# A change to a kernel

A Trainium2 kernel in raw Bass. Each change is traced through the code before it is run; then its result is given, and at the end why.

## The inputs

From the reference program:

~~~python
kernel_name = 'mk_seq_postln_d1_jaxref_r4_f3a9bd'
_drawn_inputs = setup_inputs
def setup_inputs(seed: int=0):
    np.random.seed(seed)
    _w = jnp.asarray
    def _L0_attn_setup():
        import jax, jax.numpy as jnp
        import numpy as np
        B, L, D = (2, 512, 256)
        H = 16
        DH = D // H
        def rope_tables(seq_len, dim):
            inv_freq = 1.0 / 10000.0 ** (jnp.arange(0, dim, 2, dtype=jnp.float32) / dim)
            t = jnp.arange(seq_len, dtype=jnp.float32)
            freqs = jnp.outer(t, inv_freq)
            emb = jnp.concatenate([freqs, freqs], -1)
            return (jnp.cos(emb), jnp.sin(emb))
        def rotate_half(x):
            x1, x2 = (x[..., :x.shape[-1] // 2], x[..., x.shape[-1] // 2:])
            return jnp.concatenate([-x2, x1], axis=-1)
        key = jax.random.key(seed)
        k1, k2, k3 = jax.random.split(key, 3)
        x = jax.random.normal(k1, (B, L, D), dtype=jnp.float32)
        Wqkv = jax.random.normal(k2, (D, 3 * D), dtype=jnp.float32) / np.sqrt(D)
        Wo = jax.random.normal(k3, (D, D), dtype=jnp.float32) / np.sqrt(D)
        return {'x': x, 'Wqkv': Wqkv, 'Wo': Wo}
    _L0_attn_in = _L0_attn_setup()
    def _L0_ffn_setup():
        import jax, jax.numpy as jnp
        import numpy as np
        D, H, O, E, TOPK = (256, 1024, 256, 8, 2)
        B, S = (4, 256)
        key = jax.random.key(seed)
        ks = jax.random.split(key, 12)
        std = 0.02
        return {'hidden_states': jax.random.normal(ks[0], (B, S, D), dtype=jnp.float32), 'norm_weight': jnp.ones((D,), dtype=jnp.float32), 'router_w': jax.random.normal(ks[1], (E, D), dtype=jnp.float32) * std, 'sw1': jax.random.normal(ks[2], (D, H), dtype=jnp.float32) * (1.0 / np.sqrt(D)), 'sb1': jnp.zeros((H,), dtype=jnp.float32), 'sw2': jax.random.normal(ks[3], (H, O), dtype=jnp.float32) * (1.0 / np.sqrt(H)), 'sb2': jnp.zeros((O,), dtype=jnp.float32), 'ew1': jax.random.normal(ks[4], (E, D, H), dtype=jnp.float32) * (1.0 / np.sqrt(D)), 'eb1': jnp.zeros((E, H), dtype=jnp.float32), 'ew2': jax.random.normal(ks[5], (E, H, O), dtype=jnp.float32) * (1.0 / np.sqrt(H)), 'eb2': jnp.zeros((E, O), dtype=jnp.float32)}
    _L0_ffn_in = _L0_ffn_setup()
    _d = {'L0_attn_x': _L0_attn_in['x'], 'L0_attn_Wqkv': _L0_attn_in['Wqkv'], 'L0_attn_Wo': _L0_attn_in['Wo'], 'L0_ffn_norm_weight': _L0_ffn_in['norm_weight'], 'L0_ffn_router_w': _L0_ffn_in['router_w'], 'L0_ffn_sw1': _L0_ffn_in['sw1'], 'L0_ffn_sb1': _L0_ffn_in['sb1'], 'L0_ffn_sw2': _L0_ffn_in['sw2'], 'L0_ffn_sb2': _L0_ffn_in['sb2'], 'L0_ffn_ew1': _L0_ffn_in['ew1'], 'L0_ffn_eb1': _L0_ffn_in['eb1'], 'L0_ffn_ew2': _L0_ffn_in['ew2'], 'L0_ffn_eb2': _L0_ffn_in['eb2']}
    _x0 = _d['L0_attn_x']
    _d['L0_attn_x'] = jax.random.normal(jax.random.fold_in(jax.random.key(seed), 1), (8, 512, 256), dtype=_x0.dtype)
    del _x0
    return _d
def setup_inputs(seed=0):
    import zlib
    import numpy as np
    out = dict(_drawn_inputs(seed))
    spreads = {'L0_ffn_norm_weight': (1.0, 0.2),
     'L0_ffn_sb1': (0.0, 0.1),
     'L0_ffn_sb2': (0.0, 0.1),
     'L0_ffn_eb1': (0.0, 0.1),
     'L0_ffn_eb2': (0.0, 0.1)}
    factors = {}
    for name, (base, spread) in spreads.items():
        noise = np.random.default_rng([zlib.crc32(name.encode()), seed]).standard_normal(out[name].shape)
        drawn = base * np.exp(spread * noise) if base else spread * noise
        out[name] = jnp.asarray(drawn.astype(out[name].dtype))
    for name, factor in factors.items():
        out[name] = (out[name] * factor).astype(out[name].dtype)
    return out
~~~

## The kernel

This version passes the check below. Parts that the changes do not touch are left out, as marked.

~~~python
from contextlib import ExitStack
import concourse.bass as bass
from concourse import mybir
import numpy as np
F32 = mybir.dt.float32
F32R = mybir.dt.float32r
BF16 = mybir.dt.bfloat16
U32 = mybir.dt.uint32
I32 = mybir.dt.int32
ALU = mybir.AluOpType
ACT = mybir.ActivationFunctionType
AX_X = mybir.AxisListType.X
# ... lines 13 to 28 stand in the diff
    B = T // L
    NT = L // P
    DC = D // P
    G = 4
    HG = H // G
    U = G * NT
    NG = B * HG
# ... lines 36 to 52 left out
    assert NT == HG and NG % BODY == 0 and U == 16
# ... lines 54 to 71 stand in the diff
        prob = a.sb("prob", [P, PR, L], F32)
# ... lines 73 to 90 left out
        s_w = a.sem("w_loaded")
# ... lines 92 to 94 left out
        s_xh, s_xl = a.sem("x_hi"), a.sem("x_lo")
        s_const = a.sem("constants")
# ... lines 97 to 105 left out
        s_onrm = a.sem("o_normed")
# ... lines 107 to 132 left out
        def groups(eng, period, after_loop=None, passes=PASSES):
# ... lines 134 to 146 left out
        def heads_of(t):
# ... lines 148 to 154 stand in the diff
            out_seq = attn_out.rearrange("(b t p) d -> b p t d", t=NT, p=P)
            sp.dma_start(w[:, :, :], Wqkv.rearrange("(c p) n -> p c n", p=P)).then_inc(s_w, 16)
            sp.dma_start(xt[:, 0, :, :], x_seq[0]).then_inc(s_x[0], 16)
            sp.dma_start(cos[:, :, :], rope_cos).then_inc(s_tab, 16)
            sp.dma_start(sin[:, :, :], rope_sin).then_inc(s_tab, 16)
            sp.dma_start(xt[:, 1, :, :], x_seq[1]).then_inc(s_x[1], 16)
# ... lines 161 to 182 left out
            def period(p, it):
# ... lines 184 to 187 left out
                if valid(p + 1, NG):
                    place_max(p + 1, it)
# ... lines 190 to 195 stand in the diff
                        norm.load_attention(sp, attn_out, b)
            sp.wait_ge(s_init, 8)
# ... lines 198 to 203 stand in the diff
                lambda: pool.memset(ident[:, :], 0.0),
                lambda: pool.affine_select(out=ident[:, :], in_=ident[:, :], compare_op=ALU.not_equal, fill=1.0,
                                           base=0, pattern=[[-1, P]], channel_multiplier=1),
                lambda: pool.memset(identf[:, :], 0.0),
                lambda: pool.affine_select(out=identf[:, :], in_=identf[:, :], compare_op=ALU.not_equal, fill=1.0,
                                           base=0, pattern=[[-1, P]], channel_multiplier=1),
                lambda: pool.memset(zero, 0.0),
# ... lines 211 to 216 stand in the diff
            def x_lo(b, it):
                v = b + 1
                pool.wait_ge(s_xh, v if it is None else v + it * 2)
                pool.tensor_tensor(xl[:, b % 2], xt[:, b % 2], xh[:, b % 2].bitcast(F32), ALU.subtract).then_inc(s_xl, 1)
# ... lines 221 to 393 left out
        def _(dve):
# ... lines 395 to 472 left out
            def period(p, it):
                for u in range(U):
# ... lines 475 to 488 left out
                    if u == COPY_MAX and valid(p + 1, NG):
                        copy_max(p + 1, it)
# ... lines 491 to 522 stand in the diff
        mv = a.sb("mv", [P, 4, 2], F32)
        sd = a.sb("sd", [P, 4, 4], F32)
        ms = a.sb("ms", [P, 4, 1], F32)
        sw = [a.sb(f"sw{i}", [P, SWP, 512], F32) for i in range(2)]
        psT = [a.ps(f"psT{i}", [P, 512], F32) for i in range(2)]
# ... lines 528 to 538 stand in the diff
        s_y = a.sem("residual_added")
# ... lines 540 to 545 left out
        s_xw = a.sem("x1_weighted")
# ... lines 547 to 549 left out
# ... lines 550 to 569 stand in the diff
                        sp.dma_start(w[:, :, :].rearrange("p a b -> p (a b)").rearrange("p (c n) -> p c n", n=n),
# ... lines 571 to 592 stand in the diff
                    pool.tensor_tensor(m.sw_lo[q // SWP][:, q % SWP, :], sw[q // SWP][:, q % SWP, :],
                                       m.sw_hi[q // SWP][:, q % SWP, :].bitcast(F32), ALU.subtract).then_inc(s_swl, 1)
            pool.wait_ge(s_xw, TILES)
            pool.wait_ge(s_swl, 2 * SWP)
        SLOTS = TILES + 8
        def stages(slot, lags):
# ... lines 599 to 605 stand in the diff
                    i = turn
                    b, t = i // NT, i % NT
                    if t == 0:
                        pe.wait_ge(given.s_at[b], 16)
# ... lines 610 to 633 left out
                if route is not None:
# ... lines 635 to 638 left out
                    if i >= 2:
                        pe.wait_ge(s_lcp, i - 1)
                    for c in range(DC):
                        ins = pe.matmul(psL[i % 2][:, 0:E], m.rowsT[:, c, i * P:(i + 1) * P], rw[:, c, :],
                                        start=(c == 0), stop=(c == DC - 1))
# ... lines 644 to 650 stand in the diff
# ... lines 651 to 677 left out
                if route is not None:
                    i = route
                    act.wait_ge(s_log, i + 1)
                    act.activation(m.logits[:, i, :], psL[i % 2][:, 0:E], ACT.Copy).then_inc(s_lcp, 1)
        @block.vector
        def _(dve):
            done = [0]
            def link(ins):
# ... lines 686 to 691 stand in the diff
# ... lines 692 to 694 left out
                    dve.tensor_scalar(m.acc[:, i, :], y[:, i % 4, :], mv[:, i % 4, 0:1], sd[:, i % 4, 1:2],
                                      ALU.subtract, ALU.mult).then_inc(s_x1, 1)
# ... lines 697 to 702 left out
                if proj is not None:
                    i = proj
                    b, t = i // NT, i % NT
# ... lines 706 to 715 stand in the diff
        self.parity = k % 2
        self.n = k if it is None else k + it * 2
# ... lines 718 to 731 left out
class Shared:
    def __init__(self, a, m, first, buffers=1):
        self.m, self.first, self.buffers = m, first, buffers
        self.DC, self.D = m.rowsT.shape[1], m.acc.shape[2]
        self.HC = m.sb1.shape[1]
        self.BL = 2 * P
        self.xh = a.sb("xh", [P, 2, self.DC, self.BL], F32R)
        self.xl = a.sb("xl", [P, 2, self.DC, self.BL], F32R)
        self.h32 = a.sb("h32", [P, 4, self.BL], F32)
        self.hh = [a.sb(f"hh{i}", [P, self.HC, self.BL], F32R) for i in range(buffers)]
        self.hl = [a.sb(f"hl{i}", [P, self.HC, self.BL], F32R) for i in range(buffers)]
        self.psU = [a.ps(f"psU{i}", [P, 512], F32) for i in range(4)]
        self.psD = [a.ps(f"psD{i}", [P, 2, self.D], F32) for i in range(2)]
        self.rows_hi_ready, self.rows_lo_ready = a.sem("rows_hi"), a.sem("rows_lo")
        self.up_done = a.sem("up")
        self.relu_done = a.sem("relu")
        self.hi_ready, self.lo_ready = a.sem("hidden_hi"), a.sem("hidden_lo")
        self.down_done = a.sem("down")
        self.added = a.sem("added")
# ... lines 751 to 755 left out
    def rows_hi(self, act, n):
        n.wait(act, self.up_done, self.HC, -self.HC)
        act.activation(self.xh[:, n.parity], self.rows_of(n), ACT.Copy).then_inc(self.rows_hi_ready, 1)
    def rows_lo(self, dve, n):
        n.wait(dve, self.rows_hi_ready, 1, 1)
        dve.tensor_tensor(self.xl[:, n.parity], self.rows_of(n), self.xh[:, n.parity].bitcast(F32),
                          ALU.subtract).then_inc(self.rows_lo_ready, 1)
# ... lines 763 to 790 left out
    def down(self, pe, n, part=0, parts=1):
# ... lines 792 to 796 left out
        for step in range(part * steps, (part + 1) * steps):
# ... lines 798 to 800 left out
            ps, rows = self.psD[n.parity][:, r, :], slice(r * P, (r + 1) * P)
# ... lines 802 to 806 left out
    def add(self, dve, n):
# ... lines 808 to 814 stand in the diff
    POOLED = 2
    LOOPED = (NB - 1) // 2 * 2
    BIASED = TILES // 4
    LT = m.list_tile
# ... lines 819 to 829 stand in the diff
# ... lines 830 to 838 left out
        base = a.sb("base", [P, E], F32)
        pos = a.sb("pos", [P, TILES, E], F32)
        spot = a.sb("spot", [P, 2, TILES], F32)
        past = a.sb("past", [P, NL, E], F32)
        tef = a.sb("tef", [P, NL], F32)
# ... lines 844 to 851 stand in the diff
# ... lines 852 to 855 left out
        s_sc = [a.sem(f"rows_scattered{i}") for i in range(2)]
        s_dve = a.sem("vector_chain")
        rev = mk[:, 0:E]
# ... lines 859 to 871 stand in the diff
# ... lines 872 to 879 left out
        def _(pe):
            def do(n):
                shared.up(pe, n)
                if n.is_number(RANK_AFTER):
                    pe.wait_ge(s_both, 1)
                    pe.wait_ge(s_k, 32)
                    flat = both[:, :, :].rearrange("p t e -> p (t e)")
# ... lines 887 to 892 stand in the diff
            def do(n):
                for h in range(shared.HC):
# ... lines 895 to 900 stand in the diff
        @block.vector
        def _(dve):
# ... lines 903 to 958 left out
            def do(n):
# ... lines 960 to 969 left out
# ... lines 970 to 975 stand in the diff
            shared.rows_lo(dve, Nth(2))
            shared.add(dve, Nth(0))
# ... lines 978 to 984 left out
# ... lines 985 to 990 stand in the diff
            D = m.acc.shape[2]
            pool.memset(rows[:, :, D:], 0.0).then_inc(s_put, 1)
            pool.wait_ge(s_home, 16)
            pool.wait_ge(s_put, 1)
            per_sem = TILES // 2 * 16
            for k in range(2):
# ... lines 997 to 999 left out
                else:
                    for j in range(2):
                        pool.wait_ge(s_sc[j], per_sem)
                    pool.tensor_copy(rows[:, :, D], home[:, k, :]).then_inc(s_put, 1)
                pool.wait_ge(s_put, k + 2)
                for i in range(TILES):
                    landed = k * per_sem + 16 * (i // 2)
                    if landed:
# ... lines 1008 to 1018 stand in the diff
        self.w2 = [a.sb("w2_0", [P, HID // P, D], F32)]
        self.b1 = a.sb("b1", [P, 2, HID // P], F32)
        self.b2 = a.sb("b2", [P, 2, D], F32)
        self.s_w1 = [a.sem(f"w1_loaded{i}") for i in range(2)]
        self.s_w2 = [a.sem(f"w2_loaded{i}") for i in range(2)]
# ... lines 1024 to 1029 stand in the diff
    def load_w1(self, sp, k, e):
        src = self.sources[0]
        sp.dma_start(self.w1[k][:, :, :], src[bass.ds(e, 1)].rearrange("o (c p) h -> p (o c) h", p=P)).then_inc(self.s_w1[k], 16)
    def load_b1(self, sp, k, e):
        sp.dma_start(self.b1[:, k, :], self.sources[1][bass.ds(e, 1)].rearrange("o p h -> p (o h)")).then_inc(self.s_b1[k], 16)
    def load_w2(self, sp, k, e):
        src = self.sources[2]
# ... lines 1037 to 1047 stand in the diff
    DC, HC = D // P, HID // P
    LT = m.list_tile
    NL = m.tile_expert.shape[1]
    RT = LT // P
# ... lines 1052 to 1067 stand in the diff
        hl = a.sb("hl", [P, HC, LT], F32R)
        ys = a.sb("ys", [P, 2, RT, D], F32)
# ... lines 1070 to 1077 stand in the diff
        s_w1h, s_w1l = a.sem("w1_hi"), a.sem("w1_lo")
# ... lines 1079 to 1083 left out
        s_y = a.sem("outputs")
        s_st = [a.sem(f"stored{i}") for i in range(2)]
# ... lines 1086 to 1090 left out
        class Tile:
            def __init__(self, n, it=None, step=2):
                self.n, self.it, self.step = n, it, step
                self.k = n % 2
                self.j = n if it is None else n + it * step
            def plus(self, d):
                return Tile(self.n + d, self.it, self.step)
            def exists(self):
                return self.it is not None or 0 <= self.n < NL
            def wait(self, eng, s, per_tile, off):
                v = per_tile * self.n + off
                if self.it is None:
                    if v > 0:
                        eng.wait_ge(s, v)
                else:
                    assert v > 0
                    eng.wait_ge(s, v + self.it * (self.step * per_tile))
            def wait_pair(self, eng, s, per_use, uses):
                v = per_use * (self.n // 2 + uses)
                if self.it is None:
                    if v > 0:
                        eng.wait_ge(s[self.k], v)
# ... lines 1113 to 1122 stand in the diff
                late, out = t.plus(-1), t.plus(-3)
                if out.exists() and not (out.it is None and out.n == 0):
                    out.wait(sp, s_y, 1, -1)
                    weights.load_b2(sp, out.k, expert_of(out))
                if t.exists():
                    t.wait(sp, s_xl, 1, -1)
                    sp.dma_start(xs[:, t.k], x_tile[bass.ds(t.j, 1)].rearrange("o p r d -> p (o r) d")).then_inc(s_x[t.k], 16)
                    if not (t.it is None and t.n == 0):
                        t.wait(sp, s_w1l, WP, -WP)
                        weights.load_w1(sp, t.k, expert_of(t))
                if late.exists() and not (late.it is None and late.n == 0):
                    e = expert_of(late)
                    late.wait(sp, s_rel, HC, -HC)
                    weights.load_b1(sp, late.k, e)
                    late.wait(sp, s_w2l, WP, -WP)
                    weights.load_w2(sp, late.k, e)
# ... lines 1139 to 1146 left out
        def periods(eng, period, step=2):
# ... lines 1148 to 1150 left out
            with eng.Fori(0, passes) as it:
                for n in range(FIRST, FIRST + step):
                    period(Tile(n, it, step))
            for n in range(FIRST + passes * step, NL):
# ... lines 1155 to 1164 stand in the diff
                                   ALU.subtract).then_inc(s_w2l, 1)
            def scatter(t):
                for r in range(RT):
                    pool.indirect_dma_start(rows_y, bass.IndirectOffsetOnAxis(ap=home[:, t.n % 4, r:r + 1], axis=0),
                                            ys[:, t.k, r, :], None).then_inc(s_st[t.k], 16)
# ... lines 1170 to 1178 left out
            periods(pool, period, 4)
# ... lines 1180 to 1190 stand in the diff
                for c in range(DC):
                    for r in range(RT):
                        ins = pe.transpose(psT[:, c, r * P:(r + 1) * P], xs[:, t.k, r, c * P:(c + 1) * P], ident[:, :])
                ins.then_inc(s_tr, 1)
            def down(t, h):
# ... lines 1196 to 1200 left out
                for r in range(RT):
                    ps, rows = psD[t.k][:, r, :], slice(r * P, (r + 1) * P)
# ... lines 1203 to 1232 left out
        def _(act):
            def rows_hi(t):
                t.wait(act, s_tr, 1, 1)
                t.wait(act, s_up, HC, -HC)
                act.activation(xh[:, t.k], psT[:, :, :], ACT.Copy).then_inc(s_xh, 1)
# ... lines 1238 to 1254 left out
            def period(t):
                up, ahead = t.plus(1), t.plus(2)
                for q in range(WP):
# ... lines 1258 to 1261 left out
                    if ahead.exists():
# ... lines 1263 to 1271 stand in the diff
            def rows_lo(t):
                t.wait(dve, s_xh, 1, 1)
                t.wait_pair(dve, s_st, 16 * RT, -1)
                dve.tensor_tensor(home[:, t.n % 4, :], xs[:, t.k, :, D], spare[:, t.k, :], ALU.max)
                dve.tensor_tensor(xl[:, t.k], psT[:, :, :], xh[:, t.k].bitcast(F32), ALU.subtract).then_inc(s_xl, 1)
# ... lines 1277 to 1293 left out
            def period(t):
                was, up, ahead = t.plus(-1), t.plus(1), t.plus(2)
                for q in range(WP):
# ... lines 1297 to 1304 left out
                    if q == 1 and ahead.exists():
# ... lines 1306 to 1318 stand in the diff
    QUADS = TILES // QT
# ... lines 1320 to 1326 stand in the diff
        st = a.sb("st", [P, R, 6], F32)
# ... lines 1328 to 1336 stand in the diff
        s_nm = a.sem("mean_scaled")
        s_o = a.sem("normed")
# ... lines 1339 to 1351 stand in the diff
                    shared.hidden_lo(pool, Nth(n), h)
                    shared.hidden_lo(pool, Nth(n), h + 1)
        @block.vector
        def _(dve):
            done = [0]
            def link(ins):
# ... lines 1358 to 1364 stand in the diff
                    i, r = slot, slot % R
# ... lines 1366 to 1376 left out
                if slot >= 2:
# ... lines 1378 to 1381 left out
                    dve.scalar_tensor_tensor(sd[:, r, 2:3], mv[:, r, 0:1], -1.0, sd[:, r, 1:2], ALU.mult, ALU.mult).then_inc(s_nm, 1)
# ... lines 1383 to 1385 left out
                if h == 0 and 2 <= n <= NB + 1:
# ... lines 1387 to 1392 stand in the diff
                        shared.up(pe, Nth(n), 2 * part, 2 * part + 2)
                    if n >= 1:
# ... lines 1395 to 1402 stand in the diff
                    shared.relu(act, Nth(n), h)
# ... lines 1404 to 1410 left out
                if slot >= 3:
# ... lines 1412 to 1414 left out
                    if j >= R:
                        act.wait_ge(s_st[r], 16 * (j // R))
                    act.activation(o[:, r, :], y[:, r, :], ACT.Identity, bias=sd[:, r, 2:3], scale=sd[:, r, 1:2]).then_inc(s_o, 1)
# ... lines 1418 to 1423 stand in the diff
                for k in range(2):
                    sp.dma_start(g[:, q % RQ, k], y_quad[k, q]).then_inc(s_g[q % RQ], 16)
            for q in range(RQ):
                load(q)
            for i in range(TILES):
# ... lines 1429 to 1432 left out
                sp.dma_start(out[i * P:(i + 1) * P, :], o[:, i % R, :]).then_inc(s_st[i % R], 16)
# ... lines 1434 to 1441 stand in the diff
        self.early_blocks = EARLY_BLOCKS
        self.acc = acc
        self.rowsT = a.sb("rowsT", [P, D // P, T], F32)
        self.sw_hi = [a.sb(f"sw{i + 1}_hi", [P, D // P * HID // 512, 512], F32R) for i in range(2)]
        self.sw_lo = [a.sb(f"sw{i + 1}_lo", [P, D // P * HID // 512, 512], F32R) for i in range(2)]
        for i, cols in enumerate((HID, D)):
            for part, t in (("hi", self.sw_hi[i]), ("lo", self.sw_lo[i])):
                v = t[:, :, :].rearrange("p a b -> p (a b)").rearrange("p (c n) -> p c n", n=cols)
                if i == 0 and part == "hi":
                    self.sw1_hi = v
                elif i == 0:
                    self.sw1_lo = v
                elif part == "hi":
                    self.sw2_hi = v
                else:
                    self.sw2_lo = v
        self.sb1 = a.sb("sb1", [P, HID // P], F32)
        self.sb2 = a.sb("sb2", [P, D], F32)
        self.logits = a.sb("logits", [P, n, E], F32)
        self.gate = a.sb("gate", [P, 2, n], F32)
        self.slot = a.sb("slot", [P, 2, n], U32)
        self.tile_expert = a.sb("tile_expert", [P, lists], I32)
def layer(nc, x, xT, Wqkv, rope_cos, rope_sin, Wo, norm_w, router_wT, sw1, sb1c, sw2, sb2,
          ew1, eb1c, ew2, eb2, tri, marks, homes, out):
    T, D = x.shape
    E = ew1.shape[0]
    LT = 256
    slots = (2 * T + E * (LT - 1)) // LT * LT
    attn = nc.dram_tensor("attn_rows", (T, D), F32, kind="Internal").ap()
# ... lines 1471 to 1485 stand in the diff
    from concourse.bass_utils import run_bass_kernel_spmd
    x = np.asarray(L0_attn_x)
    B, L, D = x.shape
    T = B * L
    x2 = np.ascontiguousarray(x.reshape(T, D))
    E, _, HID = L0_ffn_ew1.shape
    DH, LT = 16, 256
# ... lines 1493 to 1498 left out
    tri = np.triu(np.ones((P, P), np.float32), 1)
    lists = (2 * T + E * (LT - 1)) // LT
    marks = np.concatenate([
        np.arange(E, 0, -1), LT * np.arange(T // LT), np.arange(lists), np.arange(T // P) > 0,
    ]).astype(np.float32)
    marks = np.ascontiguousarray(np.broadcast_to(marks, (P, marks.size)))
    homes = np.ascontiguousarray(np.arange(SPARE + 2 * T, dtype=np.float32).reshape(-1, P).T)
# ... lines 1506 to 1509 left out
        "rope_cos": by_tile(np.cos(angles)),
        "rope_sin": by_tile(np.sin(angles) * signs),
# ... lines 1512 to 1532 left out
~~~

## The check

Each version is built for the chip and then run in the instruction-level simulator with its race detector on. The run must end, and the outputs must be finite and agree with the reference within bounds. A version can fail by a data race, a semaphore race, a deadlock, NaN or inf, wrong values, a read of memory that it has not written, or a refusal by the build. The simulator fills memory that was never written with NaN and refuses most reads of bytes that still belong to an earlier tile.

## Change 1, to the kernel above

~~~diff
--- before.py
+++ after.py
@@ -13,16 +13,24 @@
 P = 128
 HOME = 4
 SPARE = 4 * P
+class Program:
+    def __init__(self, nc, ctx):
+        self.nc, self.ctx = nc, ctx
+        self.block = ctx.enter_context(nc.Block())
+        self.ended = []
+    def after_last(self, eng):
+        for s, v in self.ended:
+            eng.wait_ge(s, v)
 class Steps:
-    def __init__(self, nc, ctx, tag):
-        self.nc, self.ctx, self.tag = nc, ctx, tag
+    def __init__(self, pr, ctx, tag):
+        self.pr, self.ctx, self.tag = pr, ctx, tag
     def sb(self, name, shape, dt):
-        return self.ctx.enter_context(self.nc.sbuf_tensor(f"{self.tag}_{name}", shape, dt))
+        return self.ctx.enter_context(self.pr.nc.sbuf_tensor(f"{self.tag}_{name}", shape, dt))
     def ps(self, name, shape, dt):
-        return self.ctx.enter_context(self.nc.psum_tensor(f"{self.tag}_{name}", shape, dt))
+        return self.ctx.enter_context(self.pr.nc.psum_tensor(f"{self.tag}_{name}", shape, dt))
     def sem(self, name):
-        return self.ctx.enter_context(self.nc.semaphore(f"{self.tag}_{name}"))
-def attention(nc, xT, Wqkv, rope_cos, rope_sin, attn_out, slots_x, norm):
+        return self.pr.ctx.enter_context(self.pr.nc.semaphore(f"{self.tag}_{name}"))
+def attention(pr, x, xT, Wqkv, rope_cos, rope_sin, Wo, norm_w, router_wT, attn_out, slots_x, norm):
     D, T = xT.shape
     DH, L = rope_cos.shape[2], P * rope_cos.shape[1]
     H = D // DH
@@ -54,18 +62,18 @@
     Q_PIECES, K_PIECES = (1, 1, 1, 2, 2, 3), (1, 2, 3, 1, 2, 1)
     assert len(Q_PIECES) == len(K_PIECES) == TERMS
     with ExitStack() as ctx:
-        a = Steps(nc, ctx, "att")
+        a = Steps(pr, ctx, "att")
         w = a.sb("w", [P, DC, 3 * D], F32)
         cos = a.sb("cos", [P, NT, DH], F32)
         sin = a.sb("sin", [P, NT, DH], F32)
-        xt = a.sb("xt", [P, 2, DC, L], F32)
+        xt = norm.spare[:, :].rearrange("p (k c l) -> p k c l", k=2, c=DC)
         wh = a.sb("wh", [P, DC, 3 * D], F32R)
         wl = a.sb("wl", [P, DC, 3 * D], F32R)
         xh = a.sb("xh", [P, 2, DC, L], F32R)
         xl = a.sb("xl", [P, 2, DC, L], F32R)
         zero = norm.acc[:, 0:8, :].rearrange("p t d -> p (t d)")
         ident = a.sb("ident", [P, P], BF16)
-        identf = a.sb("identf", [P, P], F32)
+        identf = norm.ident
         stack = a.sb("stack", [P, 2, NT, 2, H, KR], BF16)
         qk = a.sb("qk", [P, RING, 2, G, L], BF16)
         V = a.sb("V", [P, 2, NT, H, 32], F32)
@@ -148,7 +156,7 @@
             return t[:, :].rearrange("p (h d) -> p h d", d=DH)
         def terms(stack, b, t):
             return stack[:, b % 2, t].rearrange("p i h (m d) -> p (i h) m d", d=DH)
-        block = ctx.enter_context(nc.Block())
+        block = pr.block
         @block.sync
         def _(sp):
             x_seq = xT.rearrange("(c p) (b l) -> b p c l", p=P, l=L)
@@ -190,6 +198,8 @@
                 if p == NG - NT + 1:
                     sp.wait_ge(s_zero, zeroed)
                     sp.wait_ge(s_const, 2)
+                    sp.wait_ge(s_xl, B)
+                    norm.load_constants(sp, x, Wo, norm_w, router_wT)
                     for b in range(B - 1):
                         if b >= B - 3:
                             sp.wait_ge(s_ost[b % 2], 16 * (b // 2 + 1))
@@ -198,6 +208,7 @@
             groups(sp, period, passes=PASSES - 1)
             for k in range(2):
                 sp.wait_ge(s_ost[k], 16 * (B // 2))
+            norm.load_attention(sp, attn_out, B - 1)
         @block.gpsimd
         def _(pool):
             for k, step in enumerate((
@@ -211,6 +222,8 @@
                 lambda: pool.memset(V[:, :, :, :, DH + 1:], 0.0),
                 lambda: pool.memset(V[:, :, :, :, DH:DH + 1], 1.0),
                 lambda: pool.memset(qk[96:128, :, 0, :, :], 0.0),
+                lambda: pool.memset(norm.eps[:, 0:1], 1e-5),
+                lambda: pool.memset(norm.eps[:, 1:2], 1e-8),
             )):
                 step().then_inc(s_init, 1)
                 pool.wait_ge(s_init, k + 1)
@@ -491,32 +504,47 @@
             def after_loop():
                 done[0] += LINKS * BODY * (PASSES - 1)
             groups(dve, period, after_loop)
+        pr.ended = [(s_onrm, NG)]
 EARLY_BLOCKS = 11
 class NormInputs:
-    def __init__(self, nc, ctx, T, L, D):
-        a = Steps(nc, ctx, "pre")
+    def __init__(self, pr, ctx, T, L, D, E):
+        a = Steps(pr, ctx, "pre")
+        self.NT, DC = L // P, D // P
         self.acc = a.sb("acc", [P, T // P, D], F32)
+        self.ident = a.sb("ident", [P, P], F32)
+        self.eps = a.sb("eps", [P, 2], F32)
+        self.spare = a.sb("spare", [P, 2 * DC * L], F32)
         self.s_at = [a.sem(f"attention_loaded{b}") for b in range(T // L)]
-        self.NT = L // P
+        self.s_wo, self.s_w = a.sem("projection_weights"), a.sem("norm_weights")
+        self.s_xr = [a.sem(f"residual_loaded{i}") for i in range(2)]
+        def part(start, n):
+            return self.spare[:, start:start + n]
+        self.wo = part(0, DC * D).rearrange("p (c n) -> p c n", c=DC)
+        self.first_x = part(DC * D, self.NT * D).rearrange("p (t d) -> p t d", t=self.NT)
+        self.nw = part(DC * D + self.NT * D, D)
+        self.rw = part(DC * D + self.NT * D + D, DC * E).rearrange("p (c e) -> p c e", c=DC)
+    def load_constants(self, sp, x, Wo, norm_w, router_wT):
+        x_blk = x.rearrange("(b t p) d -> b p t d", t=self.NT, p=P)
+        sp.dma_start(self.wo, Wo.rearrange("(c p) n -> p c n", p=P)).then_inc(self.s_wo, 16)
+        sp.dma_start(self.first_x, x_blk[0]).then_inc(self.s_xr[0], 16)
+        sp.dma_start(self.rw, router_wT.rearrange("(c p) e -> p c e", p=P)).then_inc(self.s_w, 16)
+        sp.dma_start(self.nw, norm_w.partition_broadcast(P)).then_inc(self.s_w, 16)
     def load_attention(self, sp, attn, b):
         src = attn.rearrange("(b t p) d -> b p t d", t=self.NT, p=P)
         sp.dma_start(self.acc[:, b * self.NT:(b + 1) * self.NT, :], src[b]).then_inc(self.s_at[b], 16)
-def norm_and_route(nc, x, attn, Wo, norm_w, router_wT, sw1, sb1c, sw2, sb2, rows, given, m):
+def norm_and_route(pr, x, attn, sw1, sb1c, sw2, sb2, tri, marks, homes, lists, given, m):
     T, D = attn.shape
     DC, NT = D // P, given.NT
-    E = router_wT.shape[1]
+    E = m.logits.shape[2]
+    rows = lists.rows
     NB = T // (NT * P)
     TILES = NB * NT
     SWP = DC * sw1.shape[1] // 512
     SPLIT_FROM = 6
     with ExitStack() as ctx:
-        a = Steps(nc, ctx, "nrm")
-        ident = a.sb("ident", [P, P], F32)
-        eps = a.sb("eps", [P, 2], F32)
-        wo = a.sb("wo", [P, DC, D], F32)
-        rw = a.sb("rw", [P, DC, E], F32)
-        nw = a.sb("nw", [P, D], F32)
-        xr = a.sb("xr", [P, 2, NT, D], F32)
+        a = Steps(pr, ctx, "nrm")
+        ident, eps, wo, rw, nw = given.ident, given.eps, given.wo, given.rw, given.nw
+        xr = [given.first_x, a.sb("xr", [P, NT, D], F32)]
         aT = a.sb("aT", [P, 2, D], F32)
         y = a.sb("y", [P, 4, D], F32)
         st = a.sb("st", [P, 4, 6], F32)
@@ -528,11 +556,9 @@
         psP = [a.ps(f"psP{i}", [P, 512], F32) for i in range(2)]
         psN = [a.ps(f"psN{i}", [P, 512], F32) for i in range(2)]
         psL = [a.ps(f"psL{i}", [P, 512], F32) for i in range(2)]
-        s_wo, s_w = a.sem("projection_weights"), a.sem("weights")
+        s_wo, s_w, s_xr = given.s_wo, given.s_w, given.s_xr
         s_sw = a.sem("shared_weights")
         s_swh, s_swl = a.sem("shared_hi"), a.sem("shared_lo")
-        s_xr = [a.sem(f"residual_loaded{i}") for i in range(2)]
-        s_id = a.sem("identity")
         s_ttr = a.sem("attn_turned")
         s_tcp = a.sem("attn_copied")
         s_prj = a.sem("projected")
@@ -550,20 +576,16 @@
         s_log = a.sem("logits")
         s_lcp = a.sem("logits_copied")
         s_dve = a.sem("vector_chain")
-        block = ctx.enter_context(nc.Block())
+        block = pr.block
         @block.sync
         def _(sp):
             x_blk = x.rearrange("(b t p) d -> b p t d", t=NT, p=P)
-            sp.dma_start(wo[:, :, :], Wo.rearrange("(c p) n -> p c n", p=P)).then_inc(s_wo, 16)
-            sp.dma_start(xr[:, 0], x_blk[0]).then_inc(s_xr[0], 16)
-            sp.dma_start(rw[:, :, :], router_wT.rearrange("(c p) e -> p c e", p=P)).then_inc(s_w, 16)
-            sp.dma_start(nw[:, :], norm_w.partition_broadcast(P)).then_inc(s_w, 16)
-            given.load_attention(sp, attn, NB - 1)
+            pr.after_last(sp)
             for b in range(NB):
                 if b >= 2:
                     sp.wait_ge(s_y, NT * (b - 1))
                 if b >= 1:
-                    sp.dma_start(xr[:, b % 2], x_blk[b]).then_inc(s_xr[b % 2], 16)
+                    sp.dma_start(xr[b % 2][:, :, :], x_blk[b]).then_inc(s_xr[b % 2], 16)
                 if b == 1:
                     for w, src in ((sw[0], sw1), (sw[1], sw2)):
                         n = src.shape[1]
@@ -571,22 +593,16 @@
                                      src.rearrange("(c p) n -> p c n", p=P)).then_inc(s_sw, 16)
                     sp.dma_start(m.sb1[:, :], sb1c).then_inc(s_sw, 16)
                     sp.dma_start(m.sb2[:, :], sb2.partition_broadcast(P)).then_inc(s_sw, 16)
+                if b == 2:
+                    lists.load(sp, tri, marks, homes)
         @block.gpsimd
         def _(pool):
-            for k, step in enumerate((
-                lambda: pool.memset(ident[:, :], 0.0),
-                lambda: pool.affine_select(out=ident[:, :], in_=ident[:, :], compare_op=ALU.not_equal, fill=1.0,
-                                           base=0, pattern=[[-1, P]], channel_multiplier=1),
-                lambda: pool.memset(eps[:, 0:1], 1e-5),
-                lambda: pool.memset(eps[:, 1:2], 1e-8),
-            )):
-                step().then_inc(s_id, 1)
-                pool.wait_ge(s_id, k + 1)
+            pr.after_last(pool)
             pool.wait_ge(s_w, 32)
             pool.wait_ge(s_sw, 64)
             for i in range(TILES):
                 pool.wait_ge(s_x1, i + 1)
-                pool.tensor_tensor(rows[:, i, 0:D], m.acc[:, i, :], nw[:, :], ALU.mult).then_inc(s_xw, 1)
+                pool.tensor_tensor(rows[:, i, 0:D], m.acc[:, i, :], nw, ALU.mult).then_inc(s_xw, 1)
                 if SPLIT_FROM - 5 <= i < SPLIT_FROM - 5 + 4 * SWP and (i - SPLIT_FROM + 5) % 2 == 0:
                     q = (i - SPLIT_FROM + 5) // 2
                     pool.wait_ge(s_swh, q + 1)
@@ -599,7 +615,7 @@
             return [slot - lag if 0 <= slot - lag < TILES else None for lag in lags]
         @block.tensor
         def _(pe):
-            pe.wait_ge(s_id, 2)
+            pr.after_last(pe)
             for slot in range(SLOTS):
                 turn, proj, norm, route = stages(slot, (0, 1, 6, 7))
                 if turn is not None:
@@ -644,7 +660,7 @@
                     ins.then_inc(s_log, 1)
         @block.scalar
         def _(act):
-            act.wait_ge(s_id, 4)
+            pr.after_last(act)
             for slot in range(SLOTS):
                 turn, dev, rms, scale, norm, route = stages(slot, (0, 2, 3, 5, 6, 7))
                 if turn is not None:
@@ -686,6 +702,7 @@
                 ins.then_inc(s_dve, 1)
                 done[0] += 1
                 dve.wait_ge(s_dve, done[0])
+            pr.after_last(dve)
             for slot in range(SLOTS):
                 proj, dev, rms = stages(slot, (1, 3, 4))
                 if dev is not None:
@@ -706,10 +723,24 @@
                     if t == 0:
                         dve.wait_ge(s_xr[b % 2], 16 * (b // 2 + 1))
                     dve.wait_ge(s_prj, i + 1)
-                    dve.tensor_tensor(y[:, i % 4, :], psP[i % 2][:, 0:D], xr[:, b % 2, t, :], ALU.add).then_inc(s_y, 1)
+                    dve.tensor_tensor(y[:, i % 4, :], psP[i % 2][:, 0:D], xr[b % 2][:, t, :], ALU.add).then_inc(s_y, 1)
                     dve.wait_ge(s_y, i + 1)
                     link(dve.bn_stats(st[:, i % 4, :], y[:, i % 4, :]))
                     dve.bn_aggr(mv[:, i % 4, :], st[:, i % 4, :]).then_inc(s_var, 1)
+        pr.ended = [(s_lcp, TILES), (s_swl, 2 * SWP)]
+class DispatchInputs:
+    def __init__(self, pr, ctx, marks, T, D):
+        a = Steps(pr, ctx, "sent")
+        self.trs = a.sb("trs", [P, P], F32)
+        self.mk = a.sb("mk", [P, marks.shape[1]], F32)
+        self.home = a.sb("home", [P, 2, T // P], F32)
+        self.rows = a.sb("rows", [P, T // P, D + HOME], F32)
+        self.s_k = a.sem("constants")
+        self.s_home = a.sem("homes_loaded")
+    def load(self, sp, tri, marks, homes):
+        sp.dma_start(self.mk[:, :], marks).then_inc(self.s_k, 16)
+        sp.dma_start(self.home[:, :, :], homes[:, SPARE // P:].rearrange("p (k t) -> p k t", k=2)).then_inc(self.s_home, 16)
+        sp.dma_start(self.trs[:, :], tri).then_inc(self.s_k, 16)
 class Nth:
     def __init__(self, k, it=None, base=0):
         self.k, self.it, self.base = k, it, base
@@ -808,7 +839,7 @@
         n.wait(dve, self.down_done, 1, 1)
         acc = self.m.acc[:, bass.ds(n.n * 2 + self.first, 2), :]
         dve.tensor_tensor(acc, self.psD[n.parity][:, :, :], acc, ALU.add).then_inc(self.added, 1)
-def shared_and_dispatch(nc, tri, marks, homes, slots_x, rows, weights, m):
+def shared_and_dispatch(pr, homes, slots_x, lists, weights, m):
     TILES, E = m.logits.shape[1], m.logits.shape[2]
     NB = m.early_blocks
     RANK_AFTER = 1
@@ -819,11 +850,9 @@
     NL = m.tile_expert.shape[1]
     MOST = TILES * P // LT
     with ExitStack() as ctx:
-        a = Steps(nc, ctx, "shr")
-        trs = a.sb("trs", [P, P], F32)
+        a = Steps(pr, ctx, "shr")
+        trs, mk, home, rows = lists.trs, lists.mk, lists.home, lists.rows
         ones = a.sb("ones", [P, P], F32)
-        mk = a.sb("mk", [P, marks.shape[1]], F32)
-        home = a.sb("home", [P, 2, TILES], F32)
         prb = a.sb("prb", [P, TILES, E], F32)
         key = a.sb("key", [P, TILES, E], F32)
         oh = a.sb("oh", [P, 2, TILES, E], F32)
@@ -844,8 +873,7 @@
         shared = Shared(a, m, 0)
         psR = a.ps("psR", [P, 512], F32)
         psC = a.ps("psC", [P, 512], F32)
-        s_k = a.sem("constants")
-        s_home = a.sem("homes_loaded")
+        s_k, s_home = lists.s_k, lists.s_home
         s_put = a.sem("homes_put")
         s_sig = a.sem("probabilities")
         s_both = a.sem("experts_marked")
@@ -859,13 +887,12 @@
         thr = mk[:, E:E + MOST]
         idx = mk[:, E + MOST:E + MOST + NL]
         first = mk[:, E + MOST + NL:E + MOST + NL + TILES]
-        assert marks.shape[1] == E + MOST + NL + TILES
-        block = ctx.enter_context(nc.Block())
+        assert mk.shape[1] == E + MOST + NL + TILES
+        block = pr.block
         @block.sync
         def _(sp):
-            sp.dma_start(mk[:, :], marks).then_inc(s_k, 16)
-            sp.dma_start(home[:, :, :], homes[:, SPARE // P:].rearrange("p (k t) -> p k t", k=2)).then_inc(s_home, 16)
-            sp.dma_start(trs[:, :], tri).then_inc(s_k, 16)
+            pr.after_last(sp)
+            weights.load_spare(sp, homes)
             sp.wait_ge(s_tile, 1)
             weights.load_first(sp, m)
         def run(eng, blocks):
@@ -887,6 +914,7 @@
                     pe.matmul(psR[:, 0:TILES * E], trs[:, :], flat, start=True, stop=True)
                     pe.matmul(psC[:, 0:TILES * E], ones[:, :], flat, start=True, stop=True).then_inc(s_rank, 1)
                 shared.down(pe, n)
+            pr.after_last(pe)
             run(pe, do)
         @block.scalar
         def _(act):
@@ -895,6 +923,7 @@
                     shared.relu(act, n, h, rounded=h % 2 == 0 or n.is_number(0) or n.is_number(1))
                 if not n.is_number(NB - 1):
                     shared.rows_hi(act, n.next())
+            pr.after_last(act)
             shared.rows_hi(act, Nth(0))
             act.activation(prb[:, :, :], m.logits[:, :, :], ACT.Sigmoid).then_inc(s_sig, 1)
             run(act, do)
@@ -970,6 +999,7 @@
                 shared.add(dve, n.before())
                 if biased:
                     add_bias(n, 1)
+            pr.after_last(dve)
             shared.rows_lo(dve, Nth(0))
             choose()
             shared.rows_lo(dve, Nth(1))
@@ -985,6 +1015,7 @@
             shared.add(dve, Nth(NB - 1))
         @block.gpsimd
         def _(pool):
+            pr.after_last(pool)
             for n in range(POOLED):
                 for h in range(shared.HC):
                     shared.hidden_lo(pool, Nth(n), h)
@@ -1008,11 +1039,11 @@
                         pool.wait_ge(s_sc[i % 2], landed)
                     pool.indirect_dma_start(slots_x, bass.IndirectOffsetOnAxis(ap=m.slot[:, k, i:i + 1], axis=0),
                                             rows[:, i, :], None).then_inc(s_sc[i % 2], 16)
-            for k in range(2):
-                pool.wait_ge(s_sc[k], 2 * per_sem)
+        pr.ended = [(shared.added, NB)]
+        return [(s, TILES * 16) for s in s_sc]
 class ExpertWeights:
-    def __init__(self, nc, ctx, ew1, eb1c, ew2, eb2):
-        a = Steps(nc, ctx, "ew")
+    def __init__(self, pr, ctx, ew1, eb1c, ew2, eb2, list_tile):
+        a = Steps(pr, ctx, "ew")
         E, D, HID = ew1.shape
         self.last = E - 1
         self.w1 = [a.sb("w1_0", [P, D // P, HID], F32)]
@@ -1024,6 +1055,8 @@
         self.s_b1 = [a.sem(f"b1_loaded{i}") for i in range(2)]
         self.s_b2 = [a.sem(f"b2_loaded{i}") for i in range(2)]
         self.sources = ew1, eb1c, ew2, eb2
+        self.spare = a.sb("spare", [P, 2, list_tile // P], F32)
+        self.s_spare = a.sem("spare_loaded")
     def add_second(self, a):
         for w in (self.w1, self.w2):
             w.append(a.sb(f"w{len(w)}_{w[0].shape[1]}", [P, w[0].shape[1], w[0].shape[2]], F32))
@@ -1037,11 +1070,14 @@
         sp.dma_start(self.w2[k][:, :, :], src[bass.ds(e, 1)].rearrange("o (c p) d -> p (o c) d", p=P)).then_inc(self.s_w2[k], 16)
     def load_b2(self, sp, k, e):
         sp.dma_start(self.b2[:, k, :], self.sources[3][bass.ds(e, 1), :].to_broadcast([P, self.b2.shape[2]])).then_inc(self.s_b2[k], 16)
+    def load_spare(self, sp, homes):
+        k, r = self.spare.shape[1:]
+        sp.dma_start(self.spare[:, :, :], homes[:, 0:k * r].rearrange("p (k r) -> p k r", k=k)).then_inc(self.s_spare, 16)
     def load_first(self, sp, m):
         e = sp.value_load(m.tile_expert[0:1, 0:1], min_val=0, max_val=self.last)
         for load in (self.load_w1, self.load_b1, self.load_w2, self.load_b2):
             load(sp, 0, e)
-def experts(nc, slots_x, weights, homes, rows_y, m):
+def experts(pr, slots_x, weights, sent, ident, rows_y, m):
     w1, w2, b1, b2 = weights.w1, weights.w2, weights.b1, weights.b2
     s_w1, s_w2, s_b1, s_b2 = weights.s_w1, weights.s_w2, weights.s_b1, weights.s_b2
     D, HID = rows_y.shape[1], w1[0].shape[2]
@@ -1052,16 +1088,15 @@
     WP = HC // 2
     assert NL % 2 == 1 and RT * D == 512 and DC * LT == 512
     with ExitStack() as ctx:
-        a = Steps(nc, ctx, "exp")
+        a = Steps(pr, ctx, "exp")
         weights.add_second(a)
-        ident = a.sb("ident", [P, P], F32)
-        w1h = a.sb("w1h", [P, DC, HID], F32R)
-        w1l = a.sb("w1l", [P, DC, HID], F32R)
         w2h = a.sb("w2h", [P, HC, D], F32R)
         w2l = a.sb("w2l", [P, HC, D], F32R)
         xs = a.sb("xs", [P, 2, RT, slots_x.shape[1]], F32)
+        w1h = a.sb("w1h", [P, DC, HID], F32R)
+        w1l = a.sb("w1l", [P, DC, HID], F32R)
         home = a.sb("home", [P, 4, RT], U32)
-        spare = a.sb("spare", [P, 2, RT], F32)
+        spare, s_spare = weights.spare, weights.s_spare
         xh = a.sb("xh", [P, 2, DC, LT], F32R)
         xl = a.sb("xl", [P, 2, DC, LT], F32R)
         hh = a.sb("hh", [P, HC, LT], F32R)
@@ -1070,8 +1105,6 @@
         psT = a.ps("psT", [P, DC, LT], F32)
         psU = [a.ps(f"psU{i}", [P, 2, LT], F32) for i in range(WP)]
         psD = [a.ps(f"psD{i}", [P, RT, D], F32) for i in range(2)]
-        s_id = a.sem("identity")
-        s_spare = a.sem("spare_loaded")
         s_x = [a.sem(f"rows_loaded{i}") for i in range(2)]
         s_tr = a.sem("rows_turned")
         s_xh, s_xl = a.sem("rows_hi"), a.sem("rows_lo")
@@ -1113,10 +1146,12 @@
                 else:
                     assert v > 0
                     eng.wait_ge(s[self.k], v + self.it * (self.step // 2 * per_use))
-        block = ctx.enter_context(nc.Block())
+        block = pr.block
         @block.sync
         def _(sp):
-            sp.dma_start(spare[:, :, :], homes[:, 0:2 * RT].rearrange("p (k r) -> p k r", k=2)).then_inc(s_spare, 16)
+            pr.after_last(sp)
+            for landed in sent:
+                sp.wait_ge(*landed)
             def expert_of(t):
                 return sp.value_load(m.tile_expert[0:1, bass.ds(t.j, 1)], min_val=0, max_val=weights.last)
             def step(t):
@@ -1155,10 +1190,7 @@
                 period(Tile(n))
         @block.gpsimd
         def _(pool):
-            pool.memset(ident[:, :], 0.0).then_inc(s_id, 1)
-            pool.wait_ge(s_id, 1)
-            pool.affine_select(out=ident[:, :], in_=ident[:, :], compare_op=ALU.not_equal, fill=1.0,
-                               base=0, pattern=[[-1, P]], channel_multiplier=1).then_inc(s_id, 1)
+            pr.after_last(pool)
             def w2_lo(t, q):
                 t.wait(pool, s_w2h, WP, q + 1)
                 pool.tensor_tensor(w2_piece(w2l, q), w2_piece(w2[t.k], q), w2_piece(w2h, q).bitcast(F32),
@@ -1180,11 +1212,9 @@
             last = Tile(NL - 1)
             last.wait(pool, s_y, 1, 1)
             scatter(last)
-            for k in range(2):
-                pool.wait_ge(s_st[k], 16 * RT * ((NL + 1 - k) // 2))
         @block.tensor
         def _(pe):
-            pe.wait_ge(s_id, 2)
+            pr.after_last(pe)
             def turn(t):
                 t.wait_pair(pe, s_x, 16, 1)
                 t.wait(pe, s_xl, 1, 0)
@@ -1263,9 +1293,10 @@
                         w1_hi(ahead, q)
                     if up.exists():
                         w2_hi(up, q)
-            rows_hi(Tile(0))
+            pr.after_last(act)
             for q in range(WP):
                 w1_hi(Tile(0), q)
+            rows_hi(Tile(0))
             periods(act, period)
         @block.vector
         def _(dve):
@@ -1306,13 +1337,16 @@
                         rows_lo(ahead)
                 if ahead.exists():
                     w1_lo(ahead, WP - 1)
+            pr.after_last(dve)
             dve.wait_ge(s_spare, 16)
-            rows_lo(Tile(0))
             for q in range(WP):
                 w1_lo(Tile(0), q)
+            rows_lo(Tile(0))
             periods(dve, period, 4)
             output(Tile(NL - 1))
-def combine(nc, rows_y, out, m):
+        pr.ended = [(s_y, NL)]
+        m.landed = [(s_st[k], 16 * RT * ((NL + 1 - k) // 2)) for k in range(2)]
+def combine(pr, rows_y, eps, out, m):
     T, D = out.shape
     TILES = T // P
     R, QT, RQ = 8, 2, 6
@@ -1320,7 +1354,7 @@
     NB = TILES // 2 - m.early_blocks
     AHEAD = 2
     with ExitStack() as ctx:
-        a = Steps(nc, ctx, "out")
+        a = Steps(pr, ctx, "out")
         g = a.sb("g", [P, RQ, 2, QT, D], F32)
         y = a.sb("y", [P, R, D], F32)
         o = a.sb("o", [P, R, D], F32)
@@ -1328,9 +1362,7 @@
         mv = a.sb("mv", [P, R, 2], F32)
         sd = a.sb("sd", [P, R, 3], F32)
         shared = Shared(a, m, 2 * m.early_blocks, buffers=2)
-        eps = a.sb("eps", [P, 1], F32)
         s_g = [a.sem(f"outputs_loaded{i}") for i in range(RQ)]
-        s_eps = a.sem("eps_set")
         s_y1 = a.sem("second_added")
         s_var = a.sem("variance")
         s_sd = a.sem("deviation")
@@ -1339,13 +1371,14 @@
         s_y = a.sem("summed")
         s_st = [a.sem(f"stored{i}") for i in range(R)]
         s_dve = a.sem("vector_chain")
-        block = ctx.enter_context(nc.Block())
+        block = pr.block
         def wait_outputs(eng, i):
             q = i // QT
             if i % QT == 0:
                 eng.wait_ge(s_g[q % RQ], 32 * (q // RQ + 1))
         @block.gpsimd
         def _(pool):
+            pr.after_last(pool)
             for slot in range(TILES + 2):
                 n, h = divmod(2 * (slot - 1), shared.HC)
                 if 0 <= n < NB:
@@ -1358,7 +1391,7 @@
                 ins.then_inc(s_dve, 1)
                 done[0] += 1
                 dve.wait_ge(s_dve, done[0])
-            dve.memset(eps[:, :], 1e-5).then_inc(s_eps, 1)
+            pr.after_last(dve)
             shared.rows_lo(dve, Nth(0))
             for slot in range(TILES + 2):
                 if slot < TILES:
@@ -1387,6 +1420,7 @@
                     shared.add(dve, Nth(n - 2))
         @block.tensor
         def _(pe):
+            pr.after_last(pe)
             for n in range(NB + 1):
                 for part in range(4):
                     if n < NB:
@@ -1395,8 +1429,8 @@
                         shared.down(pe, Nth(n - 1), part, 4)
         @block.scalar
         def _(act):
+            pr.after_last(act)
             shared.rows_hi(act, Nth(0))
-            act.wait_ge(s_eps, 1)
             for slot in range(TILES + 3):
                 n, h = divmod(2 * slot, shared.HC)
                 if n < NB:
@@ -1418,6 +1452,9 @@
         @block.sync
         def _(sp):
             y_quad = rows_y[SPARE:].rearrange("(k q t p) d -> k q p t d", k=2, t=QT, p=P)
+            pr.after_last(sp)
+            for landed in m.landed:
+                sp.wait_ge(*landed)
             def load(q):
                 if q >= RQ:
                     sp.wait_ge(s_y, QT * (q - RQ + 1))
@@ -1434,8 +1471,8 @@
             for r in range(R):
                 sp.wait_ge(s_st[r], 16 * (TILES // R))
 class Carried:
-    def __init__(self, nc, ctx, acc, T, D, E, HID, list_tile):
-        a = Steps(nc, ctx, "all")
+    def __init__(self, pr, ctx, acc, T, D, E, HID, list_tile):
+        a = Steps(pr, ctx, "all")
         n = T // P
         self.list_tile = list_tile
         lists = (2 * T + E * (list_tile - 1)) // list_tile
@@ -1471,15 +1508,18 @@
     slots_x = nc.dram_tensor("slots_x", (slots, D + HOME), F32, kind="Internal").ap()
     rows_y = nc.dram_tensor("rows_y", (SPARE + 2 * T, D), F32, kind="Internal").ap()
     with ExitStack() as ctx:
-        given = NormInputs(nc, ctx, T, P * rope_cos.shape[1], D)
-        attention(nc, xT, Wqkv, rope_cos, rope_sin, attn, slots_x, given)
-        m = Carried(nc, ctx, given.acc, T, D, E, sw1.shape[1], LT)
-        weights = ExpertWeights(nc, ctx, ew1, eb1c, ew2, eb2)
-        with nc.sbuf_tensor("all_rows", [P, T // P, D + HOME], F32) as rows:
-            norm_and_route(nc, x, attn, Wo, norm_w, router_wT, sw1, sb1c, sw2, sb2, rows, given, m)
-            shared_and_dispatch(nc, tri, marks, homes, slots_x, rows, weights, m)
-        experts(nc, slots_x, weights, homes, rows_y, m)
-        combine(nc, rows_y, out, m)
+        pr = Program(nc, ctx)
+        given = NormInputs(pr, ctx, T, P * rope_cos.shape[1], D, E)
+        attention(pr, x, xT, Wqkv, rope_cos, rope_sin, Wo, norm_w, router_wT, attn, slots_x, given)
+        m = Carried(pr, ctx, given.acc, T, D, E, sw1.shape[1], LT)
+        with ExitStack() as until_used:
+            weights = ExpertWeights(pr, until_used, ew1, eb1c, ew2, eb2, LT)
+            with ExitStack() as until_sent:
+                lists = DispatchInputs(pr, until_sent, marks, T, D)
+                norm_and_route(pr, x, attn, sw1, sb1c, sw2, sb2, tri, marks, homes, lists, given, m)
+                sent = shared_and_dispatch(pr, homes, slots_x, lists, weights, m)
+            experts(pr, slots_x, weights, sent, given.ident, rows_y, m)
+        combine(pr, rows_y, given.eps, out, m)
 def kernel(L0_attn_x, L0_attn_Wqkv, L0_attn_Wo, L0_ffn_norm_weight, L0_ffn_router_w, L0_ffn_sw1, L0_ffn_sb1,
            L0_ffn_sw2, L0_ffn_sb2, L0_ffn_ew1, L0_ffn_eb1, L0_ffn_ew2, L0_ffn_eb2):
     import concourse.bacc as bacc
~~~

### Trace

1. The diff in order.
   - `Program` holds one block for the whole kernel. `after_last` waits on `pr.ended`, and semaphores live in `pr.ctx` to the end.
   - Attention: `xt` becomes a view of `norm.spare`, `identf` becomes `norm.ident`, two eps memsets are appended, SP waits `s_xl >= B` and calls `load_constants`, and `load_attention(B-1)` moves here. `ended=[(s_onrm,NG)]`.
   - Norm: constants come from `given`, `xr` becomes two tensors, `lists.load` runs at b==2. `ended=[(s_lcp,TILES),(s_swl,2*SWP)]`.
   - Shared/dispatch: buffers come from `DispatchInputs`, `load_spare` is added, the final pool waits on `s_sc` become `sent`. `ended=[(added,NB)]`.
   - Experts: `xs` moves before `w1h`, the identity setup goes, `w1_hi`/`w1_lo` of tile 0 go before `rows_hi`/`rows_lo`. `ended=[(s_y,NL)]`, and the pool waits on `s_st` become `m.landed`.
   - Combine: eps is given, and SP waits `m.landed`.

2. Sizes: T=4096, D=256, TILES=32, B=8, NG=32, and NL=(8192+2040)//256=39. The views in `spare` use 512+1024+256+16=1808 words of 2048, so they are in bounds.

3. Is `xt` still read when `load_constants` overwrites it? The last reader shown is `pool.tensor_tensor(xl..., xt..., xh...)`, which increments `s_xl` once per call. It waits `s_xh`, so the high-part read is earlier. SP waits `s_xl >= 8` at p==29, after every batch. Pool does not need SP there. The overwrite is ordered.

4. Who writes `ident` and `eps` before norm reads them? Pool does, in the init list, with `pool.wait_ge(s_init, k + 1)` after each. The eps steps are appended last, so earlier `s_init` values keep their meaning. Pool's later `s_xl` increments feed the projections and hence `s_onrm`, so `after_last` covers both. Combine gets a [P,2] eps where it had [P,1]; its use is in left-out lines and is not guessed at.

5. Attention to norm. `s_onrm >= 32` follows the last DVE normalisation, which needs the last matmuls and exponentials, so PSUM reuse is ordered. The final output stores may still be reading their staging buffer. SP passes both `s_ost` waits before any load of its section in `norm_and_route`. ACT and DVE writes of `aT` and `y` do not wait on `s_ost`; whether those bytes meet the staging buffer depends on left-out allocations. An exposure remains, without printed proof of overlap.

6. DRAM. `attn` batch 7 is read after `s_ost[k] >= 16*4` for both k. `slots_x` is zeroed before `s_zero`, waited at p==29. The expert loads of `slots_x` follow `sent`, which is 32*16=512 on each of two semaphores. Per semaphore, 2 lists * 16 tiles * 16 = 512, so the count agrees. `rows_y` is read after `m.landed`: 16*2*((39+1)//2)=640 for k=0 and 16*2*(39//2)=608 for k=1. Tiles 0,2..38 number 20 and odd ones 19, giving 640 and 608. These agree.

7. Norm to shared. `s_lcp >= 32` needs all logits. Pool finishes its own norm program, including `s_xw >= TILES`, before entering the shared one. `s_swl >= 8` comes after `s_sw >= 64`, so `sb1` and `sb2` have landed. `mk`, `home` and `trs` are loaded by SP at b==2 after `after_last`; consumers shown wait `s_k` 32 and `s_home` 16.

8. Shared to experts: can an engine write `rows` while scatters still read it? From the end of `weights`, trs 512, mk 95*4=380, home 256 and rows 33280 reach about 34430 bytes. Experts place w1_1, w2_1, w2h and w2l in 32768 bytes, xs in 4160, and `w1h` starts at 36928, past `rows`. The early `w1_hi(Tile(0))` and `w1_lo` therefore miss it. w1_1, w2_1 and xs are written by SP DMAs after `sent`. `w2h` does overlap, but ACT writes it only after `rows_hi(Tile(0))`, which waits `s_tr`, which follows `s_x`, whose load follows `sent`. `w2l` waits `s_w2h`. This closes.

9. Does the reordering at the start of experts deadlock? ACT `w1_hi(Tile(0))` needs `s_w1[0]` from `load_first`, issued in the previous phase. DVE `w1_lo` needs only `s_w1h`. `rows_hi` needs `s_tr`, and PE needs `s_x[0]>=16`, issued in SP's first step, where `t.wait(sp, s_xl, 1, -1)` gives no wait. No cycle. `spare` is loaded in the shared phase and DVE waits `s_spare` 16.

10. Experts to combine. `s_y >= 39` implies all down products, splits and weight loads are consumed. The last scatters may still read `ys` and `home`. From the weights base, experts put `home` near 71824 and `ys` at about 96432 to 100528. Combine has g 24576, y 8192, o 8192, small tiles to 41312, xh and xl to 49504, h32 to 53600, hh to 69984, hl to 86368. `ys` is clear. `home`, the offset list, lies inside `hl0`, in the 1 KiB piece h=1.

11. Who writes that piece, and can it meet the offset read? `shared.hidden_lo(pool, Nth(n), h + 1)` on Pool at slot 1 does. Pool also issued the last scatter earlier in its own program, and the Trainium skill (DMA page) says Q7 cores generate SWDGE descriptors, for which the indices are needed. The write also follows rows_hi, up and relu. No completion wait on `s_st` orders it, though, and the skill does not say when offsets are read. This is a risk, not a certain failure. Combine's `g` loads follow `m.landed`, and `y` follows `s_g`.

12. Semaphores no longer recycle. The printed ones number under the 256 on the core, of which some are reserved, by a rough count, and none is reused across phases, so no stale value can satisfy a wait. PSUM is still scoped per phase and ordered by `ended`.

13. Forecast. The ordering lines match the counts, and the placement of `w1h` past `xs` keeps the early `w1` writes clear of `rows`. The riskiest new access is Pool's `hidden_lo` over the bytes of `home`; Pool's own issue of the scatter before it, with index use during descriptor generation, speaks for it without a semaphore. The staging stores in step 5 are second. A pass is more likely than not, with a data race as the alternative.

Verdict before the run: it passes the check (chance of passing: 64 in 100).

### Result

The version failed with a data race.

~~~text
RaceCondition: Single-core race (core 0)
WRITE(out_hl0) without proper synchronization with prior op READ(exp_home) that updates exp_stored1 to 592, but this WRITE only waited on exp_stored1 >= 576.
Prior Instruction I-9467 :  PL DMACopy out=[dt.float32@rows_y_set:[[256, 8704], [1, 256]]] in=[dt.float32@exp_ys_set+512:[[1024, 128], [1, 256]], dt.uint32@exp_home_set+2:[[8, 128], [1, 1]], R[Pool_last_index_9465]] queue=qPoolDynamic mode=Copy oob_is_err=True cce_op=AluOpType.bypass single_packet=False ant_dge_precooked=False  update:S[exp_stored1]+=16
Current Instruction I-11098 :  PL TensorTensor wait:S[out_relu]>=2 out=[dt.float32r@out_hl0_set+256:[[2048, 128], [1, 256]]] in=[dt.float32@out_h32_set+256:[[1024, 128], [1, 256]], dt.float32@out_hh0_set+256:[[2048, 128], [1, 256]]] op=AluOpType.subtract  update:S[out_hidden_lo]++1
~~~

## Trying a fix

Step 11 found it. The WRITE is Pool's `hidden_lo` over `out_hl0_set+256`. The READ of `exp_home_set+2` is tile 37's first scatter, raising `exp_stored1` from 576 to 592; the WRITE counted only 576. Pool needs both totals in `m.landed`, which only SP awaits.

~~~diff
--- before.py
+++ after.py
@@ -1380,4 +1380,6 @@
         def _(pool):
             pr.after_last(pool)
+            for landed in m.landed:
+                pool.wait_ge(*landed)
             for slot in range(TILES + 2):
                 n, h = divmod(2 * (slot - 1), shared.HC)
~~~

Pool now waits for 640 and 608 before its first `hidden_lo`, so every read of `home` and `ys` has ended. All counted scatters are already issued by Pool itself, so no deadlock arises. Other engines' early writes in combine end before `home` by step 10's arithmetic: `hh` stops at 69984 and `home` starts near 71824. No memory is added. A later race in combine, hidden by this one, is the main remaining risk. Chance of passing: 88 in 100.

The patched version passed the check.

The pass confirms that Pool's two completion waits remove the reported race and bring no deadlock; the patched version was not run on a chip. The patch cures the fault. It gives Pool back the completion waits it had before change 1, now behind `pr.after_last(pool)`. Only the overlap of Pool's first `hidden_lo` with the last scatters is given up; PE, ACT and DVE still enter `combine` without those waits, and one block still holds all phases.

## Why change 1 failed

The deciding rule, from the message, is that an indirect DMA's offset read counts as open until the DMA's semaphore. The Trainium skill's DMA page gives the completion semaphore as the ordering available. Change 1 removed Pool's own closing waits on `s_st` in `experts`, and the phase's own block with them; entry on `s_y` alone does not replace them. What harm a chip would show is unclear.

The trace in hindsight. Step 10 found the exact overlap and step 11 the exact write, and called it a risk. Step 13 then let it go: "Pool's own issue of the scatter before it, with index use during descriptor generation, speaks for it without a semaphore." That assumed issue order protects a DMA's operand. The printed code already treated it otherwise: the removed Pool waits on `s_st`, and `wait_pair(dve, s_st, 16 * RT, -1)` before `home` is rewritten. The Trainium skill's GPSIMD page also warns that consecutive Pool instructions are no barrier between Q7 cores, while a pair of them generates descriptors. Step 6 applied its totals to the readers of `rows_y` alone.

Step 10's finding that `ys` was clear (96432 against 86368) holds.

Step 5's exposure of the attention staging buffer is unchanged in the patched version, and neither run reported it.

To carry over. When a phase-end wait on indirect-DMA completion moves to another engine, place the DMA's data and its offset list in the next phase's layout, and require that every write to those bytes is ordered after a wait for the full count or an explicit drain of Pool, by the writing engine's own wait or drain or through a semaphore that follows another engine's; Pool having issued the DMA itself is neither.
